# A change to a kernel

A Trainium2 kernel in raw Bass for eight cores. Each change is traced through the code before it is run; then its result is given, and at the end why.

## The inputs

From the reference program:

~~~python
kernel_name = 'mk_seq_postln_d1_jaxref_1024_9dcb24'
def setup_inputs(seed: int = 0):
    np.random.seed(seed)
    _w = jnp.asarray
    def _L0_attn_setup():
        import jax, jax.numpy as jnp
        import numpy as np
        B, S, D = (4, 2048, 1024)
        key = jax.random.key(seed)
        k1, k2 = jax.random.split(key)
        x = jax.random.normal(k1, (B, S, D), dtype=jnp.float32)
        W = jax.random.normal(k2, (2 * D, D), dtype=jnp.float32) * 0.02
        return {'x': x, 'W': W}
    _L0_attn_in = _L0_attn_setup()
    def _L0_ffn_setup():
        import jax, jax.numpy as jnp
        import numpy as np
        DIM = 1024
        def _reference_tuple_inner(x, W_r, W_k, W_v, mu_r, mu_k):
            B, T, C = x.shape
            x_prev = jnp.concatenate([jnp.zeros((B, 1, C), x.dtype), x[:, :-1, :]], axis=1)
            xr = mu_r * x + (1.0 - mu_r) * x_prev
            xk = mu_k * x + (1.0 - mu_k) * x_prev
            r = jax.nn.sigmoid(jnp.einsum('btc,dc->btd', xr, W_r))
            k = jnp.einsum('btc,dc->btd', xk, W_k)
            k_act = jnp.square(jax.nn.relu(k))
            out = r * jnp.einsum('btc,dc->btd', k_act, W_v)
            new_state = x[:, -1, :]
            return (out, new_state)
        key = jax.random.key(seed)
        ks = jax.random.split(key, 6)
        B, T, C = (8, 2048, DIM)
        x = jax.random.normal(ks[0], (B, T, C), dtype=jnp.float32)
        s = 1.0 / np.sqrt(C)
        W_r = jax.random.uniform(ks[1], (C, C), jnp.float32, -s, s)
        W_k = jax.random.uniform(ks[2], (C, C), jnp.float32, -s, s)
        W_v = jax.random.uniform(ks[3], (C, C), jnp.float32, -s, s)
        mu_r = jax.random.uniform(ks[4], (C,), jnp.float32)
        mu_k = jax.random.uniform(ks[5], (C,), jnp.float32)
        return {'x': x, 'W_r': W_r, 'W_k': W_k, 'W_v': W_v, 'mu_r': mu_r, 'mu_k': mu_k}
    _L0_ffn_in = _L0_ffn_setup()
    _d = {
        "L0_attn_x": _L0_attn_in["x"],
        "L0_attn_W": _L0_attn_in["W"],
        "L0_ffn_W_r": _L0_ffn_in["W_r"],
        "L0_ffn_W_k": _L0_ffn_in["W_k"],
        "L0_ffn_W_v": _L0_ffn_in["W_v"],
        "L0_ffn_mu_r": _L0_ffn_in["mu_r"],
        "L0_ffn_mu_k": _L0_ffn_in["mu_k"],
    }
    _x0 = _d["L0_attn_x"]
    _d["L0_attn_x"] = jax.random.normal(jax.random.fold_in(jax.random.key(seed), 1), (8, 2048, 1024), dtype=_x0.dtype)
    del _x0
    return _d
~~~

## The kernel

This version passes the check below. Parts that the changes do not touch are left out, as marked.

~~~python
import contextlib
import itertools
import numpy as np
import concourse.bass as bass
import concourse.mybir as mybir
from concourse.bass_utils import run_bass_kernel_spmd
F32 = mybir.dt.float32
BF16 = mybir.dt.bfloat16
AF = mybir.ActivationFunctionType
ALU = mybir.AluOpType
AX = mybir.AxisListType
S, D = 2048, 1024
NCH = D // 128
NQ = S // 128
EPS = 1e-5
BASE = 16_416
KB = 1024
# ... lines 18 to 24 stand in the diff
    nc = bass.Bass("TRN2", target_bir_lowering=False)
    def din(name, shape):
        return nc.dram_tensor(name, shape, F32, kind="ExternalInput").ap()
    x0_d = din("x0", [D, S])
# ... lines 29 to 39 left out
    def at(name, shape, dt, off):
        return nc.alloc_sbuf_tensor_at(name, shape, dt, offset=BASE + off, align_bytes=4).ap()
    def hilo(name, n, w, off):
        hi = at(name + "H", [128, n * w], BF16, off).rearrange("p (c w) -> p c w", w=w)
        lo = at(name + "L", [128, n * w], BF16, off + 2 * n * w).rearrange("p (c w) -> p c w", w=w)
        return hi, lo
    oA, oB, oC, oD, oE, oF, oG = 0, 32 * KB, 64 * KB, 96 * KB, 128 * KB, 160 * KB, 176 * KB
    oST = 192 * KB
    oX = oST + NST * STG_B
    oM = oX + 4 * KB
    K = [hilo("K0", 8, 512, oA), hilo("K1", 8, 512, oB), hilo("K2", 8, 512, oC), hilo("K3", 8, 512, oE)]
    V = [hilo("V0", 4, 1024, oA + 16 * KB), hilo("V1", 4, 1024, oB + 16 * KB),
# ... lines 52 to 63 stand in the diff
    def seven(name, w, off):
        return at(name, [128, 7 * w], BF16, off).rearrange("p (m w) -> p m w", w=w)
    UO = {o: (seven(f"UO{o}H", 512, o), seven(f"UO{o}L", 512, o + 7 * KB))
          for o in (oC, oC + 14 * KB, oG, oF)}
    def unit_out(u):
        return UO[oC + u % 2 * 14 * KB if u < 5 else oF if u == 7 else oG]
# ... lines 70 to 84 stand in the diff
          for i, o in enumerate([oA + 16 * KB, oA + 20 * KB, oB + 24 * KB, oB + 28 * KB, oD + 8 * KB, oD + 12 * KB])]
    IDN = at("IDN", [128, 128], F32, oM)
# ... lines 87 to 95 stand in the diff
    MV = [at(f"MV{i}", [128, 2], F32, oM + 1200 + 8 * i) for i in range(2)]
    VE = [at(f"VE{i}", [128, 1], F32, oM + 1216 + 4 * i) for i in range(2)]
    RS = [at(f"RS{i}", [128, 1], F32, oM + 1224 + 4 * i) for i in range(2)]
    NEGH = at("NEGH", [128, 1], F32, oM + 1232)
    CONST0 = nc.alloc_sbuf_tensor_at("CONST0", [128, 1], F32, offset=BASE + oM + 1236, align_bytes=4)
    nc.const_aps.register(F32, 0.0, CONST0.ap())
    NM = [at(f"NM{i}", [128, 1], F32, oM + 1240 + 4 * i) for i in range(2)]
    NB = [at(f"NB{i}", [128, 1], F32, oM + 1248 + 4 * i) for i in range(2)]
    SM = [at(f"SM{i}", [128, 1], F32, oM + 1256 + 4 * i) for i in range(2)]
    SQ = [at(f"SQ{i}", [128, 1], F32, oM + 1264 + 4 * i) for i in range(2)]
    MUR1 = at("MUR1", [128, NCH], F32, oM + 1272)
    MUK1 = at("MUK1", [128, NCH], F32, oM + 1304)
    ZERO = at("ZERO", [128, 512], F32, oX)
    PS = [nc.alloc_psum_tensor(f"ps{i}", [128, 512], F32).ap() for i in range(8)]
    stack = contextlib.ExitStack()
    def sem(name):
        return stack.enter_context(nc.semaphore(name))
    ld_c = sem("ld_c")
    ld_st = [sem(f"ld_st{i}") for i in range(NST)]
    ld_z, st_x1, st_xt = ([sem(f"{n}{i}") for i in range(2)] for n in ("ld_z", "st_x1", "st_xt"))
    st_zero, st_w = sem("st_zero"), sem("st_w")
# ... lines 117 to 123 stand in the diff
    pe_m = {m: sem(f"pe_m{m}") for m in range(1, 8)}
    v_step, v_st, v_p, v_pt = sem("v_step"), sem("v_st"), sem("v_p"), sem("v_pt")
    v_negm, v_z, v_var, v_x1 = sem("v_negm"), sem("v_z"), sem("v_var"), sem("v_x1")
    v_ut, v_w, v_mx, v_ac = sem("v_ut"), sem("v_w"), sem("v_mx"), sem("v_ac")
    v_c = {k: sem(f"v_c{k}") for k in (11, 22, 21, 12)}
    v_u = {k: sem(f"v_u{k}") for k in (2, 3, 4)}
    v_last = sem("v_last")
    v_rm, v_y, v_init = sem("v_rm"), sem("v_y"), sem("v_init")
    a_st, a_p, a_pt, a_exp, a_xt = sem("a_st"), sem("a_p"), sem("a_pt"), sem("a_exp"), sem("a_xt")
    a_w, a_mx, a_ac, a_u1, a_y = sem("a_w"), sem("a_mx"), sem("a_ac"), sem("a_u1"), sem("a_y")
    a_re, a_ka, a_sig = sem("a_re"), sem("a_ka"), sem("a_sig")
    a_sm, a_nm, a_sq = sem("a_sm"), sem("a_nm"), sem("a_sq")
    g_rs, g_nb, g_s, g_add = sem("g_rs"), sem("g_nb"), sem("g_s"), sem("g_add")
    g_step, g_zero = sem("g_step"), sem("g_zero")
    def xs(tt, cc, x):
        return "st", x0_d[cc * 128:(cc + 1) * 128, tt * 512:(tt + 1) * 512], x[0][:, cc, :], x[1][:, cc, :]
    def ws(d, h, cc, w):
        c = slice(h * 512, (h + 1) * 512)
        return "st", d[cc * 128:(cc + 1) * 128, c], w[0][:, cc, c], w[1][:, cc, c]
    CH = []
    N = {}
    def add(name, items):
        N[name] = (len(CH), len(CH) + len(items))
# ... lines 147 to 150 left out
    def mixed(x):
        tt, p = 3 - x % 16 // 4, x % 4
        add(f"m{x}", [("m", x1t_d[c * 128:(c + 1) * 128, tt * 512 + 127:tt * 512 + 640], 2 * x + e)
                      for e, c in enumerate((p + 4, p))])
    add("first", [y for cc in range(NCH) for y in (xs(0, cc, XP[0]), ws(wk_d, 0, cc, WK), ws(wk_d, 1, cc, WK))])
    add("wv", [ws(wv_d, h, cc, WV) for h in range(2) for cc in range(NCH)])
    add("x1", [xs(1, cc, XP[1]) for cc in range(NCH)])
    unit(0)
    unit(1)
    add("x2", [xs(2, cc, XP[2]) for cc in range(NCH)])
    for u in range(2, 7):
        unit(u)
    add("x3", [xs(3, cc, XP[3]) for cc in range(NCH)])
    unit(7)
    add("xq0", [xs(0, cc, XQ[0]) for cc in range(NCH)])
    add("xq2", [xs(2, cc, XQ[2]) for cc in range(NCH)])
    unit(8)
    unit(9)
    add("xq1a", [xs(1, cc, XQ[1]) for cc in range(4)])
    unit(10)
    add("xq1b", [xs(1, cc, XQ[1]) for cc in range(4, 8)])
# ... lines 172 to 175 left out
    for n in range(len(CH)):
        i = n % NST if n < N["m0"][0] else (n - N["m0"][0]) % 4
        PLACE.append(i)
        OLD.append(last.get(i))
        NTH.append(1 if OLD[n] is None else NTH[OLD[n]] + 1)
        last[i] = n
    def landed(wait, n):
        wait(ld_st[PLACE[n]], 16 * NTH[n])
    n_plain = list(itertools.accumulate(1 if c[0] == "st" else 0 for c in CH))
    def plain(n):
# ... lines 186 to 193 stand in the diff
        tt, j = ss // 4, ss % 4
        return ("V" if (j >= 2) != (tt == 3) else "K"), j % 2, tt
    def G(q):
        return q // 4 + 1
    def first(q):
        return sum(G(p) for p in ORDER[:POS[q]])
    def wid(q, g):
        return min(512, (q + 1) * 128 - g * 512)
    def before(q):
# ... lines 203 to 214 stand in the diff
        return (3 - n % 8 // 2) * 512
    PROD = {1: (2, 0), 2: (0, 1), 3: (6, 2), 4: (1, 6), 5: (3, 3), 6: (4, 4), 7: (5, 5)}
    ORDER_P = (1, 2, 6, 7, 5, 4, 3)
    QUARTERS = [(i, j, u) for u in range(2) for i, j in ((0, 0), (1, 1), (1, 0), (0, 1))]
    BANKS = (0, 1, 2, 3, 6, 7)
    BANKS8 = (4, 5, 2, 3, 6, 7, 0, 1)
    def bank(n, k):
        t = 7 * n + ORDER_P.index(k)
        return PS[BANKS[t % 6] if t < 14 else BANKS8[(t - 14) % 8]]
    def kept(wait, n):
        for i in range(3):
            wait(st_o[i], 16 * ((n - i + 2) // 3))
    def product_read(wait, n, k):
        if k == 1:
            wait(a_u1, n + 1)
        elif k in (6, 7, 5):
            wait(v_u[{6: 2, 7: 3, 5: 4}[k]], n + 1)
        else:
            wait(v_c[{2: 11, 4: 21, 3: 12}[k]], n + 1)
# ... lines 234 to 239 left out
    def pair_free(wait, x):
        if x >= 6:
            wait(v_ac, 2 * (x - 1))
        elif x >= 4:
            wait(pe_s, 40)
        elif x > 0:
            wait(v_ac, 2 * x)
        else:
            wait(v_pt, first(8) + 3)
    def sync_program(sy):
# ... lines 250 to 255 left out
        def load(n):
            if OLD[n] is not None:
# ... lines 258 to 260 left out
                elif old[0] == "m":
                    sy.wait_ge(v_mx, old[2] + 1)
                elif old[2] < 11 and OLD[n] == N[f"u{old[2]}"][0]:
# ... lines 264 to 272 left out
        def load_unit(x):
            if x < 32:
                for n in range(*N[f"m{x}"]):
                    load(n)
                return
            pair_free(sy.wait_ge, x)
            b, p = x // 4 - 8, x % 4
            t0 = (3 - b) * 512
            for e, c in enumerate((p + 4, p)):
                sy.dma_start(out=tp(x)[:, e * 512:(e + 1) * 512],
                             in_=ka_d[c * 128:(c + 1) * 128, t0:t0 + 512]).then_inc(ld_t[x % 2], 16)
# ... lines 284 to 307 left out
        def store_rows(g):
# ... lines 309 to 313 left out
            for h in range(2):
                c = slice(h * 512, (h + 1) * 512)
# ... lines 316 to 319 left out
        sy.dma_start(out=IDN, in_=ident_d).then_inc(ld_c, 16)
        sy.dma_start(out=MASK, in_=mask_d).then_inc(ld_c, 16)
        sy.dma_start(out=MUR, in_=mur_d).then_inc(ld_c, 16)
        sy.dma_start(out=MUK, in_=muk_d).then_inc(ld_c, 16)
        for n in range(12, N["xq2"][0] + 5):
            load(n)
# ... lines 326 to 351 stand in the diff
            elif q == 11:
                loads(N["u10"][0], N["xq1b"][0] + 1)
            elif q == 10:
                loads(*N["u11"])
            elif q == 9:
                sy.wait_ge(pe_s, first(8) + 3)
# ... lines 358 to 360 left out
                for i in range(2):
                    sy.wait_ge(st_xt[i], 16 * (POS[11] + 1))
                sy.wait_ge(st_zero, 32)
                load_unit(0)
                load_unit(1)
                load_slot(0, 5, ld_w[0])
            elif q == 8:
                sy.wait_ge(st_w, 32 * 12)
                load_slot(0, 6, ld_wg)
                load_unit(2)
                load_slot(0, 2, ld_wg)
            elif q == 7:
                load_unit(3)
            elif q == 5:
                for i in range(2):
                    sy.wait_ge(st_xt[i], 16 * (POS[7] + 1))
                load_unit(4)
        for x in (5, 6, 7):
            load_unit(x)
        for b in range(12):
            s = b // 4
            for u in range(2):
                y, t = 4 * b + 4 + 2 * u, 2 * (b - 8) + u
                def refill(y):
                    x = y + 4 if y + 4 < 32 else y + 2
                    if 32 <= x < 48 or y + 4 < 32:
                        if x == 8:
                            for i in range(2):
                                sy.wait_ge(st_xt[i], 16 * 16)
                        if x == 32:
                            kept(sy.wait_ge, 32)
                        load_unit(x)
                def store(k):
                    store_out(8 * b + k)
                    if k in (0, 2, 3, 5, 6) and b % 4 < 3:
                        i = 5 * (b % 4) + (0, 2, 3, 5, 6).index(k)
                        if i == 0 and b == 0:
                            sy.wait_ge(pe_pv, 40)
                            sy.wait_ge(pe_s, 40)
                        elif i == 0:
                            sy.wait_ge(pe_m[3], 8)
                        elif i == 10 and b == 2:
# ... lines 403 to 435 left out
    def gpsimd_program(gp):
        done = [0]
        def step(ins):
            ins.then_inc(g_step, 1)
            done[0] += 1
            gp.wait_ge(g_step, done[0])
        def load_z(q):
            gp.dma_start(out=Z[POS[q] % 2], in_=xtok_d[q * 128:(q + 1) * 128, :]).then_inc(ld_z[POS[q] % 2], 16)
# ... lines 444 to 455 left out
        def sums(x):
# ... lines 457 to 465 left out
            elif x == 5:
                gp.wait_ge(v_pt, 40)
# ... lines 468 to 494 left out
        for m, q in enumerate(ORDER):
# ... lines 496 to 500 left out
            gp.wait_ge(v_x1, m + 1)
            gp.dma_start(out=x1_d[q * 128:(q + 1) * 128, :], in_=Z[m % 2]).then_inc(st_x1[m % 2], 16)
            for i in range(2):
                gp.wait_ge(a_xt, 2 * m + i + 1)
                dst = x1t_d[i * 512:(i + 1) * 512, (q + 1) * 128:(q + 2) * 128].rearrange("(c p) s -> p c s", p=128)
                gp.dma_start(out=dst, in_=XTS[i].rearrange("p (c s) -> p c s", s=128)).then_inc(st_xt[i], 16)
# ... lines 507 to 529 left out
    def tensor_program(te):
        def triple(out, a, b, at_first, at_last):
            te.matmul(out, a[0], b[0], start=at_first, stop=False)
            te.matmul(out, a[0], b[1], start=False, stop=False)
            return te.matmul(out, a[1], b[0], start=False, stop=at_last)
        def staged(n):
            te.wait_ge(v_st, plain(n))
        for cc in range(NCH):
            staged(3 * cc + 1)
            for j in range(8):
                if j == 4:
                    staged(3 * cc + 2)
                c = slice(j * 128, (j + 1) * 128)
                mm = triple(PS[j], (WK[0][:, cc, c], WK[1][:, cc, c]),
                            (XP[0][0][:, cc, :], XP[0][1][:, cc, :]), cc == 0, cc == NCH - 1)
                if cc == NCH - 1:
                    mm.then_inc(pe_p, 1)
        for ss in range(2, 16):
            kind, h, tt = proj(ss)
            for cc in range(NCH):
                if ss < 4:
                    staged(N["wv"][0] + 8 * (ss - 2) + cc)
                elif ss % 4 == 0:
                    staged(N[f"x{tt}"][0] + cc)
                for j in range(4):
                    if cc == 0:
                        te.wait_ge(v_p, 4 * (ss - 2) + j + 1)
                    x = XP[tt]
                    if kind == "K":
                        c = slice((4 * h + j) * 128, (4 * h + j + 1) * 128)
                        a = (WK[0][:, cc, c], WK[1][:, cc, c])
                        b = (x[0][:, cc, :], x[1][:, cc, :])
                    else:
                        a = tuple(y[:, cc, j * 128:(j + 1) * 128] for y in x)
                        b = tuple(y[:, cc, h * 512:(h + 1) * 512] for y in WV)
# ... lines 565 to 606 stand in the diff
            m, w = PROD[k]
            turn = 7 * n + ORDER_P.index(k)
            ps = bank(n, k)
            if 0 in parts:
                if k == 1 and n in (0, 8, 16):
                    te.wait_ge(ld_w[s], 32 * (5 if s == 0 else 7))
                elif k == 6 and u == 0:
                    te.wait_ge(v_ac, 8 * b + 8)
                elif k == 4 and n == 0:
                    te.wait_ge(ld_wg, 32 * 2)
                if turn < 4:
                    te.wait_ge(a_exp, 40)
                elif turn < 6:
                    te.wait_ge(v_z, 16)
                elif turn in (14, 15):
                    te.wait_ge(a_xt, 32)
                else:
                    old = turn - (6 if turn < 14 else 8)
                    product_read(te.wait_ge, old // 7, ORDER_P[old % 7])
            ac = AC[b % 2]
            for t in range(2 if s == 0 else 1):
                for p in parts:
                    if k in (1, 2) and u == 0 and t == 0:
                        te.wait_ge(v_ac, 8 * b + 2 * p + 1)
                    if s == 0:
                        c = slice((2 * u + t) * 128, (2 * u + t + 1) * 128)
                        mm = triple(ps[:, t * 256:(t + 1) * 256], (W[s][w][:, 0, p, c], W[s][w][:, 1, p, c]),
                                    (ac[p][0][:, m, :], ac[p][1][:, m, :]), t + p == 0, t + p == 4)
                    else:
                        c = slice(u * 128, (u + 1) * 128)
                        mm = triple(ps, (ac[p][0][:, m, c], ac[p][1][:, m, c]),
                                    (W[s][w][:, 0, p, :], W[s][w][:, 1, p, :]), p == 0, p == 3)
# ... lines 639 to 660 stand in the diff
                    ph, pl = pt[:, j * 128:(j + 1) * 128], pt[:, w + j * 128:w + (j + 1) * 128]
                    vh, vl = V[g][0], V[g][1]
                    beg, end = g == 0 and j == 0, g == n - 1 and j == nj - 1
                    te.matmul(PS[6], ph, vh[:, j, 0:512], start=beg, stop=False)
                    te.matmul(PS[7], ph, vh[:, j, 512:1024], start=beg, stop=False)
                    te.matmul(PS[6], ph, vl[:, j, 0:512], start=False, stop=False)
                    te.matmul(PS[7], ph, vl[:, j, 512:1024], start=False, stop=False)
                    te.matmul(PS[6], pl, vh[:, j, 0:512], start=False, stop=end)
# ... lines 669 to 678 stand in the diff
                for k in ORDER_P:
                    product(2 * b + u, k, (3,) if b == u == 0 and k in (1, 2) else (0, 1, 2, 3))
                    if b == 0 and u == 0 and k == 3:
                        flip_x(LAST, 0)
                        flip_x(LAST, 1)
    def vector_program(ve):
        done = [0]
        def step(ins):
            ins.then_inc(v_step, 1)
            done[0] += 1
            ve.wait_ge(v_step, done[0])
        def minus(out, high, full):
            return ve.scalar_tensor_tensor(out, high, -1.0, full, op0=ALU.mult, op1=ALU.add)
        def low_st(a, b):
            for n in range(a, b):
                _, _, hi, lo = CH[n]
                ve.wait_ge(a_st, plain(n))
                minus(lo, hi, STG[PLACE[n]][:, 0:512]).then_inc(v_st, 1)
        def low_p(ss):
            kind, h, tt = proj(ss)
            for j in range(4):
                ve.wait_ge(a_p, 4 * ss + j + 1)
                ps = PS[(ss % 2) * 4 + j]
                if kind == "K":
                    minus(K[tt][1][:, 4 * h + j, :], K[tt][0][:, 4 * h + j, :], ps).then_inc(v_p, 1)
                else:
                    c = slice(h * 512, (h + 1) * 512)
                    minus(V[tt][1][:, j, c], V[tt][0][:, j, c], ps).then_inc(v_p, 1)
        def flat(t, a, b):
            return t[:, a:b, :].rearrange("p m w -> p (m w)")
        def unit_parts(u):
            n = N[f"u{u}"][0]
            return tuple(STG[PLACE[n + k]][:, 0:512] for k in range(4)) + unit_out(u)
        def weight_1(u):
            n = N[f"u{u}"][0]
# ... lines 714 to 720 left out
            step(ve.tensor_tensor(UT[:, 0:512], b12, b11, op=ALU.subtract))
            ve.tensor_tensor(UT[:, 512:1024], b22, UT[:, 0:512], op=ALU.subtract).then_inc(v_ut, 1)
            for m, f in enumerate((b11, b21, b22)):
                ve.wait_ge(a_w, 5 * u + m + 1)
                minus(ol[:, m, :], oh[:, m, :], f)
            ve.wait_ge(v_ut, 2 * u + 1)
            ve.wait_ge(a_w, 5 * u + 4)
            step(minus(flat(ol, 3, 5), flat(oh, 3, 5), UT))
        def weight_2(u):
# ... lines 730 to 734 left out
            minus(flat(ol, 5, 7), flat(oh, 5, 7), UT).then_inc(v_w, 1)
        def weight_unit(u):
            weight_1(u)
            weight_2(u)
        ve.memset(NEGH, -0.5)
        ve.memset(CONST0.ap(), 0.0).then_inc(v_init, 1)
        low_st(0, 34)
        low_p(0)
        low_p(1)
        low_st(34, 40)
        low_p(2)
        low_st(40, 48)
# ... lines 747 to 750 left out
        low_st(*N["x2"])
# ... lines 752 to 762 left out
        low_st(*N["x3"])
# ... lines 764 to 767 left out
        low_st(*half("xq0", 0, 4))
        low_p(14)
        low_st(*half("xq0", 4, 8))
        low_p(15)
        def row_max(q, g):
# ... lines 773 to 790 stand in the diff
            for h in range(2):
                st = ve.bn_stats(BN[:, 6 * h:6 * h + 6], src[:, h * 512:(h + 1) * 512])
            step(st)
            step(ve.bn_aggr(MV[m % 2], BN))
            ve.tensor_scalar_add(VE[m % 2], MV[m % 2][:, 1:2], eps).then_inc(v_var, 1)
        def normal(m, buf):
            ve.wait_ge(g_rs, m + 1)
            return ve.tensor_scalar(buf, buf, MV[m % 2][:, 0:1], RS[m % 2],
                                    op0=ALU.subtract, op1=ALU.mult)
        def attn_rows(q):
            m = POS[q]
            ve.wait_ge(ld_z[m % 2], 16 * (m // 2 + 1))
            ve.wait_ge(pe_pv, first(q) + G(q))
            z = Z[m % 2]
            ve.scalar_tensor_tensor(z[:, 0:512], PS[6], RZ[m % 2], z[:, 0:512],
                                    op0=ALU.mult, op1=ALU.add)
            ve.scalar_tensor_tensor(z[:, 512:1024], PS[7], RZ[m % 2], z[:, 512:1024],
                                    op0=ALU.mult, op1=ALU.add).then_inc(v_z, 1)
        def attn_stats(q):
            ve.wait_ge(v_z, POS[q] + 1)
            variance(POS[q], Z[POS[q] % 2], EPS / 4)
        def mix(x):
            mu1 = MUK1 if x < 16 else MUR1
            for e, n in enumerate(range(*N[f"m{x}"])):
# ... lines 815 to 819 left out
        def low_unit(x):
            hi, lo = AC[x // 4 % 2][x % 4]
            ve.wait_ge(a_ac, 2 * x + 1)
            minus(flat(lo, 0, 3), flat(hi, 0, 3), tp(x)[:, 0:768]).then_inc(v_ac, 1)
            ve.wait_ge(a_ac, 2 * x + 2)
            minus(flat(lo, 3, 7), flat(hi, 3, 7), su(x)).then_inc(v_ac, 1)
# ... lines 826 to 861 stand in the diff
                weight_unit(8)
            if q in MIXES:
                mix(MIXES[q])
# ... lines 865 to 867 left out
        def u2(n):
# ... lines 869 to 872 left out
            add_up(SN[1], SN[0], bank(n, 6), v_u[2])
        def u3(n):
# ... lines 875 to 878 left out
            add_up(SN[2], SN[1], bank(n, 7), v_u[3])
        def u4(n):
            ve.wait_ge(v_u[3], n + 1)
            add_up(SN[1], SN[1], bank(n, 5), v_u[4])
        def quarter(b, k):
# ... lines 884 to 886 left out
            if o == 1:
                ve.wait_ge(pe_pv, 40)
            elif 3 <= o < 67:
                ve.wait_ge(st_o[o % 3], 16 * (o // 3))
            elif o >= 67:
# ... lines 892 to 897 left out
            add_up(OUT[o % 3], SN[{11: 0, 22: 2, 21: 2, 12: 1}[c]], bank(n, {11: 2, 22: 5, 21: 4, 12: 3}[c]), v_c[c])
# ... lines 899 to 904 left out
        def early(g, j, sums):
            ve.wait_ge(ld_x1[g % NROW], 16 * (g // NROW + 1))
            c = slice(j * 512, (j + 1) * 512)
            rr, x1 = RR[g % NROW][:, c], X1[g % NROW][:, c]
            step(ve.tensor_tensor(OUT[1 + j], rr, sums, op=ALU.mult))
            step(ve.tensor_tensor(x1, x1, OUT[1 + j], op=ALU.add))
        def late(g, j, ps):
            c = slice(j * 512, (j + 1) * 512)
# ... lines 913 to 915 left out
        for b in range(12):
            for u in range(2):
                n, k, y = 2 * b + u, 4 * u, 4 * b + 4 + 2 * u
                if n == 0:
# ... lines 920 to 923 left out
                    normal(15, Z[1]).then_inc(v_x1, 1)
# ... lines 925 to 964 left out
    def scalar_program(sc):
        def high_st(a, b):
            for n in range(a, b):
                landed(sc.wait_ge, n)
                sc.copy(CH[n][2], STG[PLACE[n]][:, 0:512]).then_inc(a_st, 1)
        def high_p(ss):
            kind, h, tt = proj(ss)
            for j in range(4):
                sc.wait_ge(pe_p, 4 * ss + j + 1)
                ps = PS[(ss % 2) * 4 + j]
                if kind == "K":
                    sc.copy(K[tt][0][:, 4 * h + j, :], ps).then_inc(a_p, 1)
                else:
                    sc.copy(V[tt][0][:, j, h * 512:(h + 1) * 512], ps).then_inc(a_p, 1)
        def flat(t, a, b):
            return t[:, a:b, :].rearrange("p m w -> p (m w)")
        def weight_unit(u):
            n = N[f"u{u}"][0]
            oh = unit_out(u)[0]
            if u == 8:
                sc.wait_ge(pe_s, first(12) + 4)
            elif u > 8 or u == 6:
                sc.wait_ge(st_w, 32 * u)
            elif 2 <= u < 5:
                sc.wait_ge(st_w, 32 * (u - 1))
            for m, k in enumerate((0, 2, 3)):
                landed(sc.wait_ge, n + k)
                sc.copy(oh[:, m, :], STG[PLACE[n + k]][:, 0:512]).then_inc(a_w, 1)
            for h in range(2):
                sc.wait_ge(v_ut, 2 * u + h + 1)
                sc.copy(flat(oh, 3 + 2 * h, 5 + 2 * h), UT).then_inc(a_w, 1)
        sc.wait_ge(v_init, 1)
        sc.copy(SM[0], NEGH)
        high_st(0, 34)
        high_p(0)
        high_p(1)
        high_st(34, 40)
        high_p(2)
        high_st(40, 48)
# ... lines 1004 to 1007 left out
        high_st(*N["x2"])
# ... lines 1009 to 1021 left out
        high_st(*N["x3"])
# ... lines 1023 to 1027 left out
        high_st(*half("xq0", 0, 4))
        high_p(14)
        high_st(*half("xq0", 4, 8))
        high_p(15)
        def expo(q, g):
# ... lines 1033 to 1061 stand in the diff
            for e, n in enumerate(range(*N[f"m{x}"])):
                cc = x % 4 + 4 * (1 - e)
                landed(sc.wait_ge, n)
                sc.activation(out=tp(x)[:, e * 512:(e + 1) * 512], in_=STG[PLACE[n]][:, 1:513],
                              func=AF.Identity, scale=mu[:, cc:cc + 1]).then_inc(a_mx, 1)
        def high_pieces(x):
            b, p = x // 4, x % 4
            if x == 0:
                turned(sc.wait_ge, first(7) - 1)
                turned(sc.wait_ge, first(7) - 2)
            elif x == 1:
                sc.wait_ge(pe_pv, first(8) + 3)
            elif x == 4:
                sc.wait_ge(pe_s, 40)
            elif x == 7:
                sc.wait_ge(pe_pv, 40)
            elif b >= 2 and p == 0:
# ... lines 1079 to 1083 left out
            sc.copy(flat(AC[b % 2][p][0], 0, 3), tp(x)[:, 0:768]).then_inc(a_ac, 1)
        def high_sums(x):
            sc.wait_ge(g_s, x + 1)
            sc.copy(flat(AC[x // 4 % 2][x % 4][0], 3, 7), su(x)).then_inc(a_ac, 1)
        def high_unit(x):
# ... lines 1089 to 1124 stand in the diff
                weight_unit(8)
            if q in MIXES:
                high_pieces(MIXES[q])
        scale(4)
        scale(5)
        def copy_u1(n):
# ... lines 1131 to 1133 left out
            sc.copy(SN[0], bank(n, 1)).then_inc(a_u1, 1)
        def finish(b, k):
# ... lines 1136 to 1143 left out
            elif b < 8:
                sc.activation(out=t, in_=t, func=AF.Sigmoid).then_inc(a_sig, 1)
        def stats(m):
# ... lines 1147 to 1155 left out
            sc.activation(out=x1, in_=x1, func=AF.Identity, accum_out=SM[m % 2]).then_inc(a_sm, 1)
            sc.wait_ge(a_sm, g + 1)
            sc.activation(out=NM[m % 2], in_=SM[m % 2], func=AF.Identity, scale=-1.0 / D).then_inc(a_nm, 1)
            sc.wait_ge(a_nm, g + 1)
            sc.activation(out=RR[g % NROW], in_=x1, func=AF.Square, bias=NM[m % 2],
                          accum_out=SQ[m % 2]).then_inc(a_sq, 1)
        def rows(m):
            x1 = X1[(m - 16) % NROW]
            sc.wait_ge(g_nb, m - 15)
            sc.activation(out=x1, in_=x1, func=AF.Identity, bias=NB[m % 2], scale=RS[m % 2]).then_inc(a_y, 1)
        for b in range(12):
            for u in range(2):
# ... lines 1168 to 1174 left out
                if b < 8:
                    finish(b, k)
                    if y + 2 < 32:
                        scale(y + 2)
                    high_unit(y + 1)
                    finish(b, k + 1)
# ... lines 1181 to 1187 stand in the diff
                if n > 16:
                    stats(m)
                if y < 48:
                    high_unit(y + 1)
# ... lines 1192 to 1206 left out
def kernel(L0_attn_x, L0_attn_W, L0_ffn_W_r, L0_ffn_W_k, L0_ffn_W_v, L0_ffn_mu_r, L0_ffn_mu_k):
# ... lines 1208 to 1214 left out
    if not _NC_CACHE:
        _NC_CACHE.append(build_program())
# ... lines 1217 to 1222 left out
    return np.stack([np.asarray(r["y"]) for r in res.results], axis=0).astype(np.float32)
~~~

## The check

Each version is built for the chip and then run in the instruction-level simulator with its race detector on. The run must end, and the outputs must be finite and agree with the reference within bounds. A version can fail by a data race, a semaphore race, a deadlock, NaN or inf, wrong values, a read of memory that it has not written, or a refusal by the build. The simulator fills memory that was never written with NaN and refuses most reads of bytes that still belong to an earlier tile.

## Change 1, to the kernel above

~~~diff
--- before.py
+++ after.py
@@ -18,7 +18,7 @@
 NST = 5
 NROW = 6
 STG_B = 513 * 4 + 12
-ORDER = [15, 3, 14, 2, 13, 1, 12, 0, 11, 10, 9, 8, 7, 6, 5, 4]
+ORDER = [15, 3, 14, 2, 13, 1, 0, 12, 11, 10, 9, 8, 7, 6, 5, 4]
 LAST = ORDER[-1]
 POS = {q: p for p, q in enumerate(ORDER)}
 def build_program():
@@ -52,12 +52,13 @@
          hilo("V2", 4, 1024, oC + 16 * KB), hilo("V3", 4, 1024, oF)]
     WK, WV = hilo("WK", 8, 1024, oD), hilo("WV", 8, 1024, oE)
     XP = [hilo("XP0", 8, 512, oF), hilo("XP1", 8, 512, oG), hilo("XP2", 8, 512, oF), hilo("XP3", 8, 512, oG)]
-    XQ = [hilo("XQ0", 8, 512, oE + 16 * KB), hilo("XQ1", 8, 512, oE + 16 * KB),
-          hilo("XQ2", 8, 512, oE), XP[3]]
+    XQ = [hilo("XQ0", 8, 512, oE + 16 * KB), hilo("XQ1", 8, 512, oE),
+          hilo("XQ2", 8, 512, oE + 16 * KB), XP[3]]
     STG = [at(f"STG{i}", [128, 513], F32, oST + i * STG_B) for i in range(NST)]
     PROB = at("PROB", [128, 2048], F32, oD)
+    PROBS = at("PROBS", [128, 512], F32, oD + 28 * KB)
     PH = [at(f"PH{i}", [128, 1024], BF16, o) for i, o in enumerate([oD + 24 * KB, oD + 26 * KB, oST + 4 * STG_B])]
-    PT = [at(f"PT{i}", [128, 1024], BF16, oD + 8 * KB + i * 2 * KB) for i in range(2)]
+    PT = [at(f"PT{i}", [128, 1024], BF16, o) for i, o in enumerate([oD + 8 * KB, oD + 10 * KB, oD + 30 * KB])]
     Z = [at(f"Z{i}", [128, 1024], F32, oD + 12 * KB + i * 4 * KB) for i in range(2)]
     XTS = [at(f"XTS{i}", [128, 512], F32, oD + 20 * KB + i * 2 * KB) for i in range(2)]
     UT = at("UT", [128, 1024], F32, oX)
@@ -70,15 +71,15 @@
     def slots(name, offs):
         return [at(f"{name}{m}", [128, 4096], BF16, o).rearrange("p (h c w) -> p h c w", h=2, w=512)
                 for m, o in enumerate(offs)]
-    WA = slots("WA", [oE, oE + 8 * KB, oG + 8 * KB, oF + 8 * KB, oF, oC, oG])
+    WA = slots("WA", [oE + 16 * KB, oE + 24 * KB, oG + 8 * KB, oF + 8 * KB, oF, oC, oG])
     WB = slots("WB", [oA, oA + 8 * KB, oD + 16 * KB, oA + 24 * KB, oA + 16 * KB, oB + 24 * KB, oD + 8 * KB])
     W = [WA, WB, WA]
     AC = [[(seven(f"AC{b}{p}H", 256, o), seven(f"AC{b}{p}L", 256, o + 3584)) for p, o in enumerate(offs)]
           for b, offs in enumerate([[oD + 24 * KB, oC + 8 * KB, oC + 15 * KB, oC + 22 * KB],
-                                    [oE + 16 * KB, oE + 23 * KB, oB + 8 * KB, oB + 15 * KB]])]
+                                    [oE, oE + 7 * KB, oB + 8 * KB, oB + 15 * KB]])]
     TP = [at(f"TP{i}", [128, 1024], F32, o) for i, o in enumerate([oD + 4 * KB, oB, oB + 4 * KB])]
     SU = [at(f"SU{i}", [128, 1024], F32, o) for i, o in enumerate([oX, oD])]
-    SN = [at(f"SN{i}", [128, 512], F32, o) for i, o in enumerate([oE + 30 * KB, oC + 29 * KB, oD + 4 * KB])]
+    SN = [at(f"SN{i}", [128, 512], F32, o) for i, o in enumerate([oE + 14 * KB, oC + 29 * KB, oD + 4 * KB])]
     OUT = [at(f"OUT{i}", [128, 512], F32, o) for i, o in enumerate([oD + 6 * KB, oB + 22 * KB, oST + 4 * STG_B])]
     RR = [at(f"RR{i}", [128, 1024], F32, oA + o * KB) for i, o in enumerate([0, 4, 24, 28, 8, 12])]
     X1 = [at(f"X1_{i}", [128, 1024], F32, o)
@@ -87,9 +88,9 @@
     MASK = at("MASK", [128, 128], F32, oM + 512)
     MUR = at("MUR", [128, NCH], F32, oM + 1024)
     MUK = at("MUK", [128, NCH], F32, oM + 1056)
-    NEGM = at("NEGM", [128, 1], F32, oM + 1088)
+    NEGM = [at(f"NEGM{i}", [128, 1], F32, oM + 1088 + 4 * i) for i in range(3)]
     MX4 = at("MX4", [128, 4], F32, oM + 1104)
-    Z4 = at("Z4", [128, 4], F32, oM + 1120)
+    Z4 = [at(f"Z4_{i}", [128, 4], F32, oM + (1120, 1336, 1352)[i]) for i in range(3)]
     ZC = at("ZC", [128, 1], F32, oM + 1136)
     RZ = [at(f"RZ{i}", [128, 1], F32, oM + 1140 + 4 * i) for i in range(2)]
     BN = at("BN", [128, 12], F32, oM + 1152)
@@ -117,7 +118,7 @@
     ld_w = [sem(f"ld_w{i}") for i in range(3)]
     ld_wg = sem("ld_wg")
     ld_t = [sem(f"ld_t{i}") for i in range(2)]
-    ld_pt = [sem(f"ld_pt{i}") for i in range(2)]
+    ld_pt = [sem(f"ld_pt{i}") for i in range(3)]
     st_o = [sem(f"st_o{i}") for i in range(3)]
     ld_r, ld_x1, st_y = ([sem(f"{n}{i}") for i in range(NROW)] for n in ("ld_r", "ld_x1", "st_y"))
     pe_p, pe_s, pe_t, pe_pv = sem("pe_p"), sem("pe_s"), sem("pe_t"), sem("pe_pv")
@@ -186,8 +187,7 @@
         return n_plain[n]
     def half(name, a, b):
         return N[name][0] + a, N[name][0] + b
-    CASTS = {11: N["xq1a"], 10: N["xq1b"]}
-    WITHIN = {(12, 1): half("xq2", 0, 4), (12, 3): half("xq2", 4, 8)}
+    CASTS = {13: half("xq2", 4, 8), 11: N["xq1a"], 10: N["xq1b"]}
     UNITS = {11: 9, 10: 10, 9: 11}
     MIXES = {ORDER[11 + x]: x for x in range(4)}
     def proj(ss):
@@ -203,12 +203,43 @@
         return ORDER[POS[q] - 1] if POS[q] > 0 else None
     def after(q):
         return ORDER[POS[q] + 1] if POS[q] < 15 else None
+    FIRST = [(15, 0), (15, 1), (15, 2), (15, 3), (3, 0)]
+    SCORES = {15: [(14, 0), (14, 1)], 3: [(14, 2), (14, 3), (2, 0)], 14: [(13, 0), (13, 1)],
+              2: [(13, 2), (13, 3), (1, 0), (0, 0)], 13: [(12, 0), (12, 1)], 1: [(12, 2), (12, 3)],
+              0: [(11, 0)], 12: [(11, 1), (11, 2)], LAST: []}
+    for q in range(11, LAST, -1):
+        SCORES[q] = [(q - 1, g) for g in range(G(q - 1))]
+    def ended(blocks):
+        return [c for c, g in blocks if g == G(c) - 1]
+    def place(q, g):
+        w = wid(q, g)
+        return PS[g][:, 0:w] if q > 3 else PS[5][:, 0:w] if q == 0 else PS[4][:, 0:w]
+    def prob(q, g):
+        w = wid(q, g)
+        return PROB[:, g * 512:g * 512 + w] if q > 3 else PROBS[:, 256:384] if q == 0 else PROBS[:, 0:w]
+    def there(q, g):
+        if q == 0:
+            return 2
+        p = before(q)
+        while p is not None and (G(p) <= g or (p > 3) != (q > 3)):
+            p = before(p)
+        return p
+    PTI, NPT, OLDPT, PHI, OLDPH, lastt, lasth = [], [], [], [], [], {}, {}
+    for k in range(40):
+        i = k % 3 if k < first(11) else k % 2
+        j = k % 2 if k < first(7) else 2
+        PTI.append(i)
+        OLDPT.append(lastt.get(i))
+        NPT.append(1 if OLDPT[k] is None else NPT[OLDPT[k]] + 1)
+        PHI.append(j)
+        OLDPH.append(lasth.get(j))
+        lastt[i], lasth[j] = k, k
     def turned(wait, k):
-        wait(ld_pt[k % 2], 16 * (k // 2 + 1))
-    def ph(k):
-        return PH[k % 2] if k < first(7) else PH[2]
+        wait(ld_pt[PTI[k]], 16 * NPT[k])
     def t_x(q, i):
         return 2 * POS[q] + i
+    def t_bank(q, i):
+        return PS[5] if q == 15 else PS[4 + i]
     def stage(n):
         return n // 8
     def tokens(n):
@@ -326,26 +357,26 @@
         def turn(q, g):
             k, w = first(q) + g, wid(q, g)
             sy.wait_ge(v_pt, k + 1)
-            if k >= 2:
-                sy.wait_ge(pe_pv, k - 1)
-            sy.dma_start_transpose(out=PT[k % 2][:, 0:2 * w].rearrange("p (c s) -> p c s", s=128),
-                                   in_=ph(k)[:, 0:2 * w]).then_inc(ld_pt[k % 2], 16)
+            if OLDPT[k] is not None:
+                sy.wait_ge(pe_pv, OLDPT[k] + 1)
+            sy.dma_start_transpose(out=PT[PTI[k]][:, 0:2 * w].rearrange("p (c s) -> p c s", s=128),
+                                   in_=PH[PHI[k]][:, 0:2 * w]).then_inc(ld_pt[PTI[k]], 16)
         def loads(a, b):
             for n in range(a, b):
                 load(n)
         for q in ORDER:
             for g in range(G(q)):
-                if (q, g) == (12, 3):
+                if (q, g) == (13, 3):
                     loads(*half("xq2", 5, 8))
                 elif (q, g) == (11, 2):
                     loads(*half("xq1a", 1, 4))
                 elif (q, g) == (10, 2):
                     loads(*half("xq1b", 1, 4))
                 turn(q, g)
-            if q == 12:
-                loads(*N["u8"])
-            elif q == 0:
-                loads(N["u9"][0], N["xq1a"][0] + 1)
+            if q == 13:
+                loads(N["u8"][0], N["u9"][0] + 1)
+            elif q == 12:
+                loads(N["u9"][0] + 1, N["xq1a"][0] + 1)
                 sy.wait_ge(pe_pv, first(12) + 4)
                 for m in (4, 3):
                     load_slot(0, m, ld_w[0])
@@ -565,42 +596,41 @@
                     mm = triple(PS[(ss % 2) * 4 + j], a, b, cc == 0, cc == NCH - 1)
                     if cc == NCH - 1:
                         mm.then_inc(pe_p, 1)
-        def scores(q, blocks):
-            if q == 11 and 0 in blocks:
-                staged(N["xq2"][1] - 1)
-            elif q == 7 and 0 in blocks:
-                staged(N["xq1b"][1] - 1)
-            elif q == 3:
-                staged(N["xq0"][1] - 1)
-            x = XQ[q // 4]
-            c = slice((q % 4) * 128, (q % 4 + 1) * 128)
-            for g in blocks:
-                w = wid(q, g)
-                if q < 15:
-                    te.wait_ge(a_exp, exp_before(q, g))
-                elif g < 3:
+        def scores(blocks):
+            for q, g in blocks:
+                if (q, g) in ((11, 0), (7, 0), (3, 0)):
+                    staged(N[{11: "xq2", 7: "xq1b", 3: "xq0"}[q]][1] - 1)
+                x = XQ[q // 4]
+                c = slice((q % 4) * 128, (q % 4 + 1) * 128)
+                w, p = wid(q, g), there(q, g)
+                if p is not None:
+                    te.wait_ge(a_exp, first(p) + g + 1)
+                elif q == 15 and g < 3:
                     te.wait_ge(v_p, 60)
                 else:
                     te.wait_ge(v_p, 64)
+                if q < 2:
+                    te.wait_ge(a_xt, t_x(3, 1 - q) + 1)
                 for dc in range(NCH):
-                    mm = triple(PS[g][:, 0:w], (x[0][:, dc, c], x[1][:, dc, c]),
+                    mm = triple(place(q, g), (x[0][:, dc, c], x[1][:, dc, c]),
                                 (K[g][0][:, dc, 0:w], K[g][1][:, dc, 0:w]), dc == 0, dc == NCH - 1)
                 mm.then_inc(pe_s, 1)
-        def exp_before(q, g):
-            p = before(q)
-            while G(p) <= g:
-                p = before(p)
-            return first(p) + g + 1
         def flip_x(q, i):
             e = t_x(q, i)
             te.wait_ge(v_x1, POS[q] + 1)
-            if e < 2:
+            if e == 0:
                 te.wait_ge(v_p, 64)
+            elif e == 1:
+                te.wait_ge(a_xt, 1)
+            elif q == 3 and i == 0:
+                te.wait_ge(a_exp, first(2) + 1)
+            elif q == 14:
+                te.wait_ge(a_exp, first(1 - i) + 1)
             else:
                 te.wait_ge(a_xt, e - 1)
             for j in range(4):
                 c = i * 512 + j * 128
-                mm = te.transpose(PS[4 + e % 2][:, j * 128:(j + 1) * 128], Z[POS[q] % 2][:, c:c + 128], IDN)
+                mm = te.transpose(t_bank(q, i)[:, j * 128:(j + 1) * 128], Z[POS[q] % 2][:, c:c + 128], IDN)
             mm.then_inc(pe_t, 1)
         def product(n, k, parts=(0, 1, 2, 3)):
             s, u, b = stage(n), n % 2, n // 2
@@ -639,22 +669,30 @@
             if 3 in parts:
                 mm.then_inc(pe_m[k], 1)
         te.wait_ge(ld_c, 64)
-        scores(15, range(4))
+        scores(FIRST)
         for q in ORDER:
             n = G(q)
-            prev, nxt = before(q), after(q)
+            prev = before(q)
             if q == LAST:
                 product(0, 1, (0, 1, 2))
                 product(0, 2, (0, 1, 2))
+            elif q == 3:
+                scores(SCORES[q][0:2])
+                flip_x(15, 0)
+                scores(SCORES[q][2:])
+            elif q == 13:
+                for i in range(2):
+                    scores(SCORES[q][i:i + 1])
+                    flip_x(14, i)
             else:
-                scores(nxt, range(G(nxt)))
+                scores(SCORES[q])
             for g in range(n):
                 if g == n - 1 and q < 15 and n > 1:
                     flip_x(prev, 0)
                 if g == 0 and q < 15:
                     te.wait_ge(v_z, POS[q])
                 turned(te.wait_ge, first(q) + g)
-                pt = PT[(first(q) + g) % 2]
+                pt = PT[PTI[first(q) + g]]
                 w = wid(q, g)
                 nj = w // 128
                 for j in range(nj):
@@ -669,10 +707,9 @@
                     mm = te.matmul(PS[7], pl, vh[:, j, 512:1024], start=False, stop=end)
                     if j == nj - 1:
                         mm.then_inc(pe_pv, 1)
-                    if n == 1 and j == nj - 1:
+                    if q in (1, 0) and j == nj - 1:
                         flip_x(prev, 0)
-                        flip_x(prev, 1)
-                    elif g == n - 1 and n > 1 and j == 0 and q < 15:
+                    if g == n - 1 and j == (nj - 1 if n == 1 else 0) and q not in (15, 2):
                         flip_x(prev, 1)
         for b in range(12):
             for u in range(2):
@@ -773,18 +810,19 @@
             w = wid(q, g)
             ve.wait_ge(pe_s, first(q) + g + 1)
             if g == G(q) - 1:
-                d = PS[g][:, w - 128:w]
+                d = place(q, g)[:, w - 128:w]
                 step(ve.tensor_tensor(d, d, MASK, op=ALU.add))
-            step(ve.reduce_max(MX4[:, g:g + 1], PS[g][:, 0:w], axis=AX.X))
+            step(ve.reduce_max(MX4[:, g:g + 1], place(q, g), axis=AX.X))
         def neg_max(q):
-            ve.reduce_max(NEGM, MX4[:, 0:G(q)], axis=AX.X, negate=True).then_inc(v_negm, 1)
+            ve.reduce_max(NEGM[POS[q] % 3], MX4[:, 0:G(q)], axis=AX.X, negate=True).then_inc(v_negm, 1)
         def low_p_t(q, g):
             k, w = first(q) + g, wid(q, g)
             ve.wait_ge(a_pt, k + 1)
-            minus(ph(k)[:, w:2 * w], ph(k)[:, 0:w], PROB[:, g * 512:g * 512 + w]).then_inc(v_pt, 1)
+            h = PH[PHI[k]]
+            minus(h[:, w:2 * w], h[:, 0:w], prob(q, g)).then_inc(v_pt, 1)
         def inv_sum(q):
             ve.wait_ge(a_exp, first(q) + G(q))
-            step(ve.reduce_sum(ZC, Z4[:, 0:G(q)], axis=AX.X))
+            step(ve.reduce_sum(ZC, Z4[POS[q] % 3][:, 0:G(q)], axis=AX.X))
             step(ve.tensor_scalar_mul(ZC, ZC, 2.0))
             step(ve.reciprocal(RZ[POS[q] % 2], ZC))
         def variance(m, src, eps):
@@ -826,36 +864,40 @@
         ve.wait_ge(ld_c, 64)
         for mu, mu1 in ((MUR, MUR1), (MUK, MUK1)):
             step(ve.tensor_scalar(mu1, mu, -1.0, 1.0, op0=ALU.mult, op1=ALU.add))
-        for g in range(4):
-            row_max(15, g)
-        neg_max(15)
+        def low_probs(q, a, b):
+            for g in range(a, min(b, G(q))):
+                low_p_t(q, g)
+        for c, g in FIRST:
+            row_max(c, g)
+            if c in ended([(c, g)]):
+                neg_max(c)
+        low_probs(15, 0, 2)
         for q in ORDER:
             prev, nxt = before(q), after(q)
+            early = nxt is not None and nxt not in ended(SCORES[q])
             if prev is not None:
                 attn_rows(prev)
-            low_p_t(q, 0)
-            if G(q) > 1:
-                low_p_t(q, 1)
-            if prev is not None:
                 attn_stats(prev)
             inv_sum(q)
-            if nxt is not None:
-                row_max(nxt, 0)
-            if prev is not None:
+            low_probs(q, 2, 4)
+            if early:
+                low_probs(nxt, 0, 2)
+            if q == 13:
+                low_st(*half("xq2", 0, 4))
+            for i, (c, g) in enumerate(SCORES[q]):
+                if i > 0 and q in UNITS:
+                    (weight_1, weight_2)[i - 1](UNITS[q])
+                row_max(c, g)
+                if i == 0 and prev is not None:
+                    normal(POS[prev], Z[POS[prev] % 2]).then_inc(v_x1, 1)
+                if c in ended([(c, g)]):
+                    neg_max(c)
+            if q == LAST:
                 normal(POS[prev], Z[POS[prev] % 2]).then_inc(v_x1, 1)
-            if nxt is not None:
-                for g in range(1, G(nxt)):
-                    if q in UNITS and g < 3:
-                        (weight_1, weight_2)[g - 1](UNITS[q])
-                    row_max(nxt, g)
-                neg_max(nxt)
             if prev in MIXES:
                 low_unit(MIXES[prev])
-            for g in range(1, G(q)):
-                if g > 1:
-                    low_p_t(q, g)
-                if (q, g) in WITHIN:
-                    low_st(*WITHIN[q, g])
+            if nxt is not None and not early:
+                low_probs(nxt, 0, 2)
             if q in CASTS:
                 low_st(*CASTS[q])
             if q == 12:
@@ -1033,29 +1075,24 @@
             w = wid(q, g)
             if g == 0:
                 sc.wait_ge(v_negm, POS[q] + 1)
-            p = before(q)
-            while p is not None and G(p) <= g:
-                p = before(p)
+            p = there(q, g)
             if p is not None:
                 sc.wait_ge(v_pt, first(p) + g + 1)
-            sc.activation(out=PROB[:, g * 512:g * 512 + w], in_=PS[g][:, 0:w], func=AF.Exp,
-                          bias=NEGM, scale=1.0, accum_out=Z4[:, g:g + 1]).then_inc(a_exp, 1)
+            sc.activation(out=prob(q, g), in_=place(q, g), func=AF.Exp, bias=NEGM[POS[q] % 3], scale=1.0,
+                          accum_out=Z4[POS[q] % 3][:, g:g + 1]).then_inc(a_exp, 1)
         def high_p_t(q, g):
             k, w = first(q) + g, wid(q, g)
             sc.wait_ge(a_exp, k + 1)
-            if k >= first(7):
-                turned(sc.wait_ge, k - 1)
-            elif k >= 2:
-                turned(sc.wait_ge, k - 2)
+            if OLDPH[k] is not None:
+                turned(sc.wait_ge, OLDPH[k])
             if k == first(7):
                 sc.wait_ge(v_w, 12)
-            sc.copy(ph(k)[:, 0:w], PROB[:, g * 512:g * 512 + w]).then_inc(a_pt, 1)
-        def rows_t(q):
-            for i in range(2):
-                sc.wait_ge(pe_t, t_x(q, i) + 1)
-                if q < 15:
-                    sc.wait_ge(st_xt[i], 16 * POS[q])
-                sc.copy(XTS[i], PS[4 + i]).then_inc(a_xt, 1)
+            sc.copy(PH[PHI[k]][:, 0:w], prob(q, g)).then_inc(a_pt, 1)
+        def rows_t(q, i):
+            sc.wait_ge(pe_t, t_x(q, i) + 1)
+            if q < 15:
+                sc.wait_ge(st_xt[i], 16 * POS[q])
+            sc.copy(XTS[i], t_bank(q, i)).then_inc(a_xt, 1)
         def scale(x):
             mu = MUK if x < 16 else MUR
             pair_free(sc.wait_ge, x)
@@ -1089,36 +1126,43 @@
             high_pieces(x)
             high_sums(x)
         sc.wait_ge(ld_c, 64)
-        for g in range(4):
-            expo(15, g)
+        def high_probs(q, a, b):
+            for g in range(a, min(b, G(q))):
+                high_p_t(q, g)
+        def softmax(blocks, nxt):
+            chunks = ended(blocks)
+            if nxt is not None and nxt not in chunks:
+                high_probs(nxt, 0, 2)
+            for c in chunks:
+                for g in range(G(c)):
+                    expo(c, g)
+                    if c == nxt and g == min(1, G(c) - 1):
+                        high_probs(c, 0, 2)
+        softmax(FIRST, 15)
         for q in ORDER:
-            prev, nxt = before(q), after(q)
-            high_p_t(q, 0)
-            if G(q) > 1:
-                high_p_t(q, 1)
+            prev = before(q)
+            high_probs(q, 2, 4)
             if prev in MIXES:
                 high_sums(MIXES[prev])
             if q in UNITS:
                 weight_unit(UNITS[q])
-            for g in range(2):
-                if nxt is not None and g < G(nxt):
-                    expo(nxt, g)
-            if q == 12:
-                sc.wait_ge(pe_s, first(12) + 4)
-                high_st(*WITHIN[12, 1])
-            for g in range(2, 4):
-                if g < G(q):
-                    high_p_t(q, g)
-                if (q, g) in WITHIN:
-                    high_st(*WITHIN[q, g])
-                if nxt is not None and g < G(nxt):
-                    expo(nxt, g)
+            if q == 3:
+                rows_t(15, 0)
+            softmax(SCORES[q], after(q))
+            if q == 13:
+                sc.wait_ge(pe_s, first(0) + 1)
+                high_st(*half("xq2", 0, 4))
             if q in MIXES:
                 scale(MIXES[q])
-            if prev is not None:
-                rows_t(prev)
+            if q == 13:
+                rows_t(14, 0)
+                rows_t(14, 1)
+            if q not in (15, 3, 2):
+                rows_t(prev, 0)
+            if q not in (15, 2):
+                rows_t(prev, 1)
             if q == 11:
-                sc.wait_ge(pe_s, first(0) + 1)
+                sc.wait_ge(pe_s, first(12) + 4)
             if q in CASTS:
                 high_st(*CASTS[q])
             if q == 12:
@@ -1181,7 +1225,8 @@
                     if y + 3 < 32:
                         scale(y + 3)
                     if n == 0:
-                        rows_t(LAST)
+                        rows_t(LAST, 0)
+                        rows_t(LAST, 1)
                     finish(b, k + 2)
                     finish(b, k + 3)
                     continue
~~~

### Trace

1. The hunks, in order.
- ORDER moves 0 ahead of 12.
- XQ1 and XQ2 swap places at oE and oE+16K. PROBS (oD+28K) and PT[2] (oD+30K) are new. WA0/WA1, AC[1] and SN0 move within oE.
- NEGM and Z4 become triple; ld_pt gets three semaphores.
- CASTS gains 13 and WITHIN goes. SCORES, place, prob, there and the PTI/PHI/OLD tables are new.
- Sync: turn() uses the tables; the xq2, u8 and u9 loads move.
- Tensor: scores by block list; flip_x gets new waits and the t_bank banks.
- Vector and scalar: low and high copies of chunk nxt (groups 0 and 1) move into the iteration before it. rows_t is split.

2. Positions: POS is 15:0, 3:1, 14:2, 2:3, 13:4, 1:5, 0:6, 12:7, 11:8, 10:9, 9:10, 8:11, 7:12, 6:13, 5:14, 4:15. first() gives 0, 4, 5, 9, 10, 14, 15, 16, 20, 23, 26, 29, 32, 34, 36, 38. FIRST plus SCORES issues blocks with indices 0..39 in exactly that order, so `pe_s, first(q)+g+1` names the right block.

3. Space: Z4[2] ends at oM+1368. oM = 196608+10320+4096 = 211024, and with BASE the end is 228808, below 229376. NEGM ends at 1100, before MX4 at 1104. Z4_1 starts at 1336, where MUK1 ends. It fits.

4. Does a chunk overwrite NEGM or Z4 still in use? neg_max(2) reuses NEGM[0]; its row_max follows scores (2,0), which waited `a_exp` 5, past expo(15). neg_max(1) reuses NEGM[2] after a_exp 10, past k=5..8; neg_max(12) reuses NEGM[1] after a_exp 14. Z4[0] is rewritten by expo(2), behind v_negm 4, which vector issues after inv_sum(15)'s steps. Closed.

5. Banks 4 and 5. (3,0) goes to PS4 after v_p 64. flip(15,0) goes to PS5 after v_p 64, and flip(15,1) after a_xt 1. (2,0) waits a_exp 5; flip(3,0) waits a_exp 10. (1,0) on PS4 waits a_xt 3, and (0,0) on PS5 waits a_xt 4. flip(14,0) waits a_exp 15, flip(14,1) 16. Every new owner waits for the last reader, so no bank collision arises.

6. PROBS: 1 uses columns 0..255 and 0 uses 256..383. Both wait v_pt first(2)+1 = 10, and low_p_t follows a_pt, so both readers of chunk 2's values are finished. PT[2] lies in the dead WK; its last user is k=17, and AC[0][0] is written only after turned(31), whose issue waited pe_pv 30.

7. XQ2 now overwrites XQ0: scalar waits `pe_s, first(0)+1` = 16, after (0,0), the last use. XQ1 overwrites K3 after pe_s 20, block (12,3), the last with g=3. WA0 and WA1 take XQ2's old bytes. The lines at q == 9 that would load them are left out, but `pe_s, first(8)+3` = 32 printed before them covers XQ2's last use.

8. Progress, early part. At q=13 sync loads xq2[5..7] before turn(13,3), which needs xq2[0..2] cast. Scalar needs only turned(12) for k=14, then casts. Vector has low_probs(13,2,4), low_probs(1), then low_st. Turn 12 is already issued, so it moves. The u8 and u9[0] loads need xq2[3..7], cast at the end of q=13 without turn 14. At q=12 the remaining u9 loads need weight unit 8. Before it, high_probs(11,0,2) needs turned(18) and turned(19), both issued earlier. That also moves.

9. PH tables near k=32: `j = k % 2 if k < first(7) else 2`, with first(7)=32. k=32 and k=33 both use PH[2]; OLDPH[32] is None and OLDPH[33]=32. So scalar's high copy of k=33 waits turned(32), the transpose of (7,0). Where do these copies stand now?

10. Scalar at q=8: `softmax(SCORES[q], after(q))` with SCORES[8]=[(7,0),(7,1)] and nxt=7. ended() gives [7]; it runs expo(7,0) and expo(7,1), and at g == min(1, 1) calls high_probs(7,0,2). That copies k=32, then waits turned(32), then copies k=33. Only after this come `scale(MIXES[q])` and high_pieces(0).

11. Vector at q=8: nxt=7 is in ended, so early is False. After the score loop it runs `if nxt is not None and not early: low_probs(nxt, 0, 2)`. low_p_t(7,0) waits a_pt 33, available; v_pt becomes 33. low_p_t(7,1) waits a_pt 34, which is k=33. Only afterwards comes `if q in MIXES: mix(MIXES[q])`. ORDER[11]=8, hence MIXES[8]=0 and this is mix(0).

12. Sync: can it issue turn(7,0) with v_pt 33? After the turns of q=8 (k=29..31) it enters `elif q == 8:`, with st_w 32*12, load_slot(0,6), `load_unit(2)`, load_slot(0,2). Only the next loop trip issues turn(7,0).
- load_unit(2) runs load(n) over m2.
- Placement from m0 on is `(n - N["m0"][0]) % 4`: m0 takes 0 and 1, m1 takes 2 and 3, m2 takes 0 and 1 again. OLD of m2's first item is m0's first, with old[2]=0.
- The branch is `elif old[0] == "m": sy.wait_ge(v_mx, old[2] + 1)`, which is v_mx ≥ 1.

13. Who raises v_mx first? The increment is in mix's unprinted body, but mix(0) is the first mix call and stands in vector's q=8 trip behind low_p_t(7,1). It takes scale(0)'s output, which scalar issues behind the k=33 copy. The cycle:
- sync waits v_mx 1 before turn 32;
- vector waits a_pt 34 before mix(0);
- scalar waits turned(32) before the k=33 copy, which gives a_pt 34.

14. Could another path break it? In the removed code high_p_t(7,0) and (7,1) stood at the start of trip q=7, so mix(0) and scale(0) of trip q=8 came first. For k<32 two PH halves alternate, so copying two groups ahead needs only k-2. From k=32 the single PH[2] makes the second copy need the first transpose. Each queue's waits block what follows them in its program, and no timing alters that.

15. Weighing: scores, banks, reused bytes and counts up to q=8 hold on the printed lines. The three-way cycle among sync, vector and scalar at the end of trip q=8 is met on every schedule, before any output is stored. The forecast is that the run stops there with instructions waiting for ever.

Verdict before the run: it deadlocks (chance of passing: 4 in 100).

### Result

The version deadlocked.

~~~text
DeadlockException: Deadlock detected!
simulate(): machine quiescent with 5 timeline(s) still parked — deadlock:
  Core 0: ACT waits for SP, SP waits for DVE, DVE waits for ACT.
  Core 0: ACT is stuck at I-11388 (EventSemaphore, just before kernel.py:1090): ld_pt0 (Sem120) is 208 and must be >= 224. SP I-580 (DmaTransposeAnt, kernel.py:362) would add 16, but comes 8 instructions after I-572, where SP is stuck; 3 more instructions would add to it.
  Core 0: SP is stuck at I-572 (EventSemaphore, just before kernel.py:297): v_mx (Sem165) is 0 and must be >= 1. DVE I-9529 (TensorScalarPtr, kernel.py:856) would add 1, but comes 3 instructions after I-9526, where DVE is stuck; 63 more instructions would add to it.
  Core 0: DVE is stuck at I-9526 (EventSemaphore, just before kernel.py:728): a_pt (Sem180) is 33 and must be >= 34. ACT I-11389 (TensorCopy, kernel.py:1090) would add 1, but comes 1 instruction after I-11388, where ACT is stuck; 6 more instructions would add to it.
  Core 0: PL is stuck at I-1185 (EventSemaphore, just before kernel.py:537): a_xt (Sem182) is 20 and must be >= 21. ACT I-11397 (TensorCopy, kernel.py:1095) would add 1, but comes 9 instructions after I-11388, where ACT is stuck; 11 more instructions would add to it.
  Core 0: PE is stuck at I-5207 (EventSemaphore, just before kernel.py:702): v_z (Sem160) is 11 and must be >= 12. DVE I-9535 (TensorScalarPtr, kernel.py:845) would add 1, but comes 9 instructions after I-9526, where DVE is stuck; 4 more instructions would add to it.
~~~

## Trying a fix

Steps 9 to 13 found this fault. ACT needs ld_pt0 at 224, the transpose k=32; SP needs v_mx at 1 before issuing it; DVE needs a_pt at 34 before mix(0). The repair must leave the single PH[2] one group ahead, not two, at every chunk from 7 on, because trips 7, 6 and 5 repeat the pattern.

~~~diff
--- before.py
+++ after.py
@@ -235,4 +235,6 @@
         OLDPH.append(lasth.get(j))
         lastt[i], lasth[j] = k, k
+    def ahead(q):
+        return 2 if first(q) < first(7) else 1
     def turned(wait, k):
         wait(ld_pt[PTI[k]], 16 * NPT[k])
@@ -880,5 +882,5 @@
                 attn_stats(prev)
             inv_sum(q)
-            low_probs(q, 2, 4)
+            low_probs(q, ahead(q), 4)
             if early:
                 low_probs(nxt, 0, 2)
@@ -898,5 +900,5 @@
                 low_unit(MIXES[prev])
             if nxt is not None and not early:
-                low_probs(nxt, 0, 2)
+                low_probs(nxt, 0, ahead(nxt))
             if q in CASTS:
                 low_st(*CASTS[q])
@@ -1138,9 +1140,9 @@
                     expo(c, g)
                     if c == nxt and g == min(1, G(c) - 1):
-                        high_probs(c, 0, 2)
+                        high_probs(c, 0, ahead(c))
         softmax(FIRST, 15)
         for q in ORDER:
             prev = before(q)
-            high_probs(q, 2, 4)
+            high_probs(q, ahead(q), 4)
             if prev in MIXES:
                 high_sums(MIXES[prev])
~~~

At q=8 only k=32 is copied ahead, so scale(0) and mix(0) precede the wait for turned(32). In trip 7, k=34 needs turned(33), issued before load_unit(3); trips 6 and 5 follow suit. The copies of k=33, 35, 37 and 39 precede the next exponentials that reuse PROB. Counts and space stay unchanged. The remaining risk is a race or a wait in the later stages, which the deadlock hid; it looks small. Chance of passing: 84 in 100.

The patched version passed the check.

The pass confirms that both the reported cycle and its repeat in trip 7 are gone; the patched version was not run on a chip. The cure gives up the early copies of k=33, 35, 37 and 39. "must" is too strong, since issuing `load_unit(2)` and `load_unit(3)` only after the transposes that the second copies wait for would do too. "trips 7, 6 and 5 repeat the pattern" holds for 7 alone: no load waits before turn 36, and `load_unit(4)` needs only `mix(2)`. No exponential follows k=39. Chunks 5 and 4 are ordered more than needed.

## Why change 1 failed

The deciding rule comes from the code: each queue stops at its wait, so a cycle through three queues holds on every schedule. `load_unit(2)` also stood in the q=8 branch of the passing kernel. It was protected because k=33 was copied in trip q=7, after `scale(0)` and `mix(0)`. A chip would hang too: the Trainium skill's page on debugging hangs lists unsatisfiable semaphore waits as a cause.

The trace in hindsight. The forecast was right, and steps 9 to 13 decided it. Step 8 has one slip: it puts the cast of `xq2[3]` at the end of trip q=13, but the diff casts it in mid-trip with `half("xq2", 0, 4)`, and only items 4 to 7 come at the end; the progress argument is unchanged.

Step 13 rested on the left-out body of `mix`; the message settles it by naming the DVE instruction that would raise `v_mx`. Step 7 noted that the slot-load lines at q == 9 are left out. Step 14 correctly names what protected the old order. The trace did not mention that `load_unit(3)` in the q=7 branch would close the same kind of cycle one trip later, through k=35 and `mix(1)`; the patched version avoids that too. The runs showed no second fault.

To carry over. When copies are pulled one trip earlier, check where two of them share a single buffer: the second needs the first's transpose, so no load issued before that transpose may wait for work that the consuming engine does only after the second copy.
